# Gated masked cross-attention, two attention layers and a feed-forward block

A Trainium2 kernel in raw Bass, and a series of changes to it. Each change is traced through the code, then its result is given.

The kernel first projects Q, K and V for a gated, masked attention over 16 small heads, run one batch at a time by `gated_batch`, and adds the gated result to `x`. Two further attention layers follow; each runs `body` over 16 steps, with first and last bodies peeled and the middle ones in a loop, and a feed-forward block ends the program. Values are kept as a high part and a low part so that PE can multiply them in several passes: ACT, Pool or, in the feed-forward block, DVE makes the high part, and DVE or Pool subtracts it to get the low part. PE writes eight PSUM banks that change their use from phase to phase. Each engine has its own instruction stream, and counting semaphores raised by the instructions that use a bank or buffer order its reuse.

## The inputs

The reference program's inputs, by name, type and shape:

~~~text
x: float32 [4, 256, 256]
ctx_2048: float32 [4, 256, 256]
mask_BxS2_bf1: bool [4, 256]
L0_xattn_Wq: float32 [256, 256]
L0_xattn_Wk: float32 [256, 256]
L0_xattn_Wv: float32 [256, 256]
L0_xattn_Wo: float32 [256, 256]
L0_xattn_ln_gamma: float32 [256]
L0_xattn_ln_beta: float32 [256]
L0_xattn_gate: float32 [1]
L1_xattn_ln1_scale: float32 [256]
L1_xattn_ln1_offset: float32 [256]
L1_xattn_wq1: float32 [256, 2048]
L1_xattn_bq1: float32 [2048]
L1_xattn_wk1: float32 [256, 2048]
L1_xattn_bk1: float32 [2048]
L1_xattn_wv1: float32 [256, 2048]
L1_xattn_bv1: float32 [2048]
L1_xattn_wo1: float32 [2048, 256]
L1_xattn_bo1: float32 [256]
L1_xattn_bias_k1: float32 [1, 1, 16, 128]
L1_xattn_bias_v1: float32 [1, 1, 16, 128]
L1_xattn_ln2_scale: float32 [256]
L1_xattn_ln2_offset: float32 [256]
L1_xattn_wq2: float32 [256, 2048]
L1_xattn_bq2: float32 [2048]
L1_xattn_wk2: float32 [256, 2048]
L1_xattn_bk2: float32 [2048]
L1_xattn_wv2: float32 [256, 2048]
L1_xattn_bv2: float32 [2048]
L1_xattn_wo2: float32 [2048, 256]
L1_xattn_bo2: float32 [256]
L1_xattn_bias_k2: float32 [1, 1, 16, 128]
L1_xattn_bias_v2: float32 [1, 1, 16, 128]
L1_xattn_ln_mlp_scale: float32 [256]
L1_xattn_ln_mlp_offset: float32 [256]
L1_xattn_w_fc1: float32 [256, 1024]
L1_xattn_b_fc1: float32 [1024]
L1_xattn_w_fc2: float32 [1024, 256]
L1_xattn_b_fc2: float32 [256]
~~~

## The kernel

This version passes the check below. Parts that the changes do not touch are left out, as marked.

~~~python
from contextlib import ExitStack
import numpy as np
import concourse.bass as bass
from concourse import mybir
from concourse.alu_op_type import AluOpType as ALU
ACT = mybir.ActivationFunctionType
F32 = mybir.dt.float32
F32R = mybir.dt.float32r
U8 = mybir.dt.uint8
AX_X = mybir.AxisListType.X
P = 128
BATCH, SEQ, HID = 4, 256, 256
KT = HID // P
ROWS = BATCH * SEQ
RT = ROWS // P
HEADS = 16
EPS = 1e-5
HD0 = HID // HEADS
HG0 = 4
NG0 = HEADS // HG0
SCALE0 = float(HD0) ** -0.5
LAYERS = 2
HD = 128
GH = 2
GROUPS = HEADS // GH
GW = GH * HD
SCALE = float(HD) ** -0.5
TOK = SEQ + 1
KW = SEQ + 2
BWR = HEADS + 2
STEPS = 16
BODIES = HEADS * BATCH // STEPS
WO_LAG = 6
TAIL = 3
T_LAG0, PV_LAG0 = 3, 5
TAIL0 = 7
FF = 1024
FT = FF // P
C_V, C_Q, C_K, C_SMALL, C_O, C_BV, C_END = 0, 512, 1024, 1536, 1542, 2054, 2054 + 2 * GH * BWR
C_LN, C_GATE, C_B1, C_MASK, C_COLS = 0, 16, 17, 25, 29
C0_Q, C0_K, C0_V, C0_O, C0_END = 0, 1024, 2048, 2560, 3584
def first_body(j):
    return isinstance(j, int) and j == 0
def build_program(nc, x_rows, x_t, ctx_rows, ctx_t, mask_rows, cols, ident_in, w0, wg, bo18, w2, b2, out):
    with ExitStack() as ctx:
        def sb(name, shape, dt=F32, on=ctx):
            return on.enter_context(nc.sbuf_tensor(name, shape, dt))
        def sem(name):
            return ctx.enter_context(nc.semaphore(name))
        bank = [ctx.enter_context(nc.psum_tensor(f"bank{i}", [P, 512], F32)) for i in range(8)]
# ... lines 51 to 148 left out
        SPLITS = [("xt", 0), ("xt", ROWS), ("w0", C0_Q), ("w0", C0_Q + 512), ("xt", 512), ("xt", ROWS + 512)]
        def split_aps(what, c):
            if what == "xt":
                kt, r = divmod(c, ROWS)
                return xt_raw[:, c:c + 512], hH[:, kt, r:r + 512], hL[:, kt, r:r + 512]
            return w0raw[:, c:c + 512], w0H[:, c:c + 512], w0L[:, c:c + 512]
        def projected(i):
            return bank[4 + i % 4 if i < 8 else (4 + i) % 8]
        def v0_part(b, t, g):
            return v0[:, bass.ds(b * 2 + t, 1), g * HG0 * HD0:(g + 1) * HG0 * HD0].rearrange(
                "p t (j d) -> p (t j) d", j=HG0)
        def v0p_part(t, g, lo):
            v = v0p[t][:, g * HG0:(g + 1) * HG0, :]
            return bass.AP(tensor=v.tensor, offset=v.offset + lo * HD0,
                           ap=[list(v.ap[0]), [P + 2 * HD0, HG0], [1, HD0]])
        def step(k):
            return (k // 8) % 2, (k // 4) % 2, (k // 2) % 2, k % 2
        def projects_q(k, first):
            return k % 2 == (1 if first and k < 2 else 0)
        def outputs_at(k, first, last):
            if last and k >= 14:
                return {14: (8, 9), 15: (10, 11), 17: (12, 13), 18: (14, 15)}.get(k, ())
            return () if first and k < WO_LAG else (k - WO_LAG,)
        def value_bank(j, m):
            return bank[2] if first_body(j) and m in (1, 3) else bank[6]
        def gated_outputs_at(k, first):
            if k >= HEADS:
                return {17: (0, 1), 18: (2, 3), 19: (4, 5), 22: (6, 7)}.get(k, ())
            return (k - 5,) if 5 <= k < 13 and not first else ()
        def output_bank(m, last):
            return bank[4] if last and m >= 8 and m % 2 == 1 else bank[7]
        block = ctx.enter_context(nc.Block())
        @block.sync
        def _(sp):
# ... lines 183 to 195 left out
            sp.dma_start(stage[:, C_O:C_END], wg[0, :, C_O:C_END]).then_inc(d_wo, 16)
            sp.wait_ge(g_add, 2 * BATCH)
            sp.dma_start(bo[:, :, :], bo18).then_inc(d_bo, 16)
            sp.dma_start(w2raw[:, :], w2).then_inc(d_w2, 16)
# ... lines 200 to 210 left out
        def _(pe):
            def ln_transposes(n, half):
                pe.wait_ge(ln_xn, n * RT + 4 * half + 4)
                for kt in range(KT):
                    for i in range(4):
                        mm = pe.transpose(bank[2 * half + kt][:, i * P:(i + 1) * P], xn[:, 4 * half + i, kt * P:(kt + 1) * P],
                                          ident[:, :])
                    mm.then_inc(ln_tr, 1)
# ... lines 219 to 226 left out
            def project(i, c0, inH, inL):
                half, g = divmod(i % 8, NG0)
                dst = proj_bank(i)
                for kt in range(KT):
                    c = c0 + kt * 512 + g * P
                    r = slice(half * 512, half * 512 + 512)
                    mm = three_passes(pe, dst[:, :], (w0H[:, c:c + P], w0L[:, c:c + P]),
                                      (inH[:, kt, r], inL[:, kt, r]), kt == 0, kt == KT - 1)
                mm.then_inc(pj_mm, 1)
            pe.wait_ge(sp_lo, 4)
            for i in range(8):
# ... lines 238 to 249 left out
            for i in range(RT):
                dst = proj_bank(16 + i)
                for kt in range(KT):
                    c = C0_V + kt * HID
                    r = slice(i * P, i * P + P)
                    mm = three_passes(pe, dst[:, 0:HID], (anH[:, kt, r], anL[:, kt, r]),
                                      (w0H[:, c:c + HID], w0L[:, c:c + HID]), kt == 0, kt == KT - 1)
                mm.then_inc(pj_mm, 1)
            pe.wait_ge(c_lo, 5)
            pe.wait_ge(pj_lo, 16)
            pe.wait_ge(v0_cp, 6)
            def gated_batch(b, first=False, last=False):
                for k in range(HEADS + (TAIL0 if last else 0)):
                    if k < HEADS:
                        pe.wait_ge(g_qm, b * HEADS + k + 1)
                        if not (first and k < 2):
                            pe.wait_ge(g_max, b * HEADS + k - 1)
                        for qt in range(2):
                            lhs = q0m[:, k % 4, qt * P:(qt + 1) * P]
                            dst = bank[k % 2][:, qt * SEQ:(qt + 1) * SEQ]
                            pe.matmul(dst, lhs, k0H[:, k // HG0, bass.ds(b * SEQ, SEQ)], start=True, stop=False)
                            mm = pe.matmul(dst, lhs, k0L[:, k // HG0, bass.ds(b * SEQ, SEQ)], start=False, stop=True)
                        mm.then_inc(g_s, 1)
                    for c in gated_outputs_at(k, first):
                        g, qt = divmod(c, 2)
                        before = NG0 if k < HEADS else 0
                        pe.wait_ge(g_al, b * NG0 - before + g + 1)
                        q = slice(qt * P, (qt + 1) * P)
                        w = C0_O + g * HID
                        mm = three_passes(pe, bank[6 + qt][:, 0:HID], (a0H[:, g, q], a0L[:, g, q]),
                                          (w0H[:, w:w + HID], w0L[:, w:w + HID]), g == 0, g == NG0 - 1)
                        if g == NG0 - 1:
                            mm.then_inc(g_wo, 1)
                    m = k - PV_LAG0
                    if (m >= 0 or not first) and m < HEADS:
                        n, head = b * HEADS + m, m % HEADS
                        g = head // HG0
                        if head % HG0 == 0:
                            pe.wait_ge(vp_lo, b * NG0 + m // HG0 + 1)
                            if not (first and m < 2 * HG0):
                                pe.wait_ge(g_al, b * NG0 + m // HG0 - 1)
                        pe.wait_ge(g_ptl, n + 1)
                        for tt in range(2):
                            for i, src in enumerate((pt0H, pt0L)):
                                mm = pe.matmul(bank[4 + g % 2][:, 0:SEQ], v0p[tt][:, head, :],
                                               src[:, head % 2, tt * SEQ:(tt + 1) * SEQ],
                                               start=(head % HG0 == 0 and tt == 0 and i == 0),
                                               stop=(head % HG0 == HG0 - 1 and tt == 1 and i == 1))
                        mm.then_inc(g_pv, 1)
                    m = k - T_LAG0
                    if (m >= 0 or not first) and m < HEADS:
                        n = b * HEADS + m
                        pe.wait_ge(g_norm, n + 1)
                        if first and m < 2:
                            pe.wait_ge(v0_cp, 8)
                        else:
                            pe.wait_ge(g_ptl, n - 1)
                        for tt in range(2):
                            for qt in range(2):
                                mm = pe.transpose(bank[2 + m % 2][:, tt * SEQ + qt * P:tt * SEQ + (qt + 1) * P],
                                                  p0[:, m % 4, qt, tt * P:(tt + 1) * P], ident[:, :])
                        mm.then_inc(g_t, 1)
# ... lines 312 to 314 left out
            gated_batch(BATCH - 1, last=True)
            pe.wait_ge(g_add, 2 * BATCH)
            def weights(part, slot, c, n):
                o = {"v": 0, "q": 512, "k": 1024, "o": 1536}[part] + c
                return wH[slot][:, o:o + n], wL[slot][:, o:o + n]
            def project_v(L, j, m):
# ... lines 321 to 330 left out
                mm.then_inc(v_mm, 1)
            def project_qk(L, j, u, is_q):
                slot, bp, h = (u // 4) % 2, (u // 2) % 2, u % 2
                ready, free, done, to = (w_q, q_lo, q_mm, 4) if is_q else (w_k, k_lo, k_mm, 5)
                if is_q and u == 2 and first_body(j):
                    pe.wait_ge(ln_lo, (L + 1) * 4 + 4)
                if u % 4 == 0:
                    pe.wait_ge(ready, L * GROUPS + j * 2 + u // 4 + 1)
                if not (first_body(j) and u == 0):
                    pe.wait_ge(free, L * 32 + j * 8 + u)
                inH, inL = (hH, hL) if is_q else (ctxH, ctxL)
                r = slice(bp * 512, bp * 512 + 512)
                for kt in range(KT):
                    if is_q and u == 0 and first_body(j):
                        pe.wait_ge(ln_lo, (L + 1) * 4 + kt + 1)
                    mm = three_passes(pe, bank[to][:, :], weights("q" if is_q else "k", slot, kt * GW + h * HD, HD),
                                      (inH[:, kt, r], inL[:, kt, r]), kt == 0, kt == KT - 1)
                mm.then_inc(done, 1)
# ... lines 349 to 388 left out
            def output(L, j, m, last):
# ... lines 390 to 401 left out
                if bias:
                    rt = m - 8
                    pe.wait_ge(pbt_cp, L * 2 + rt // 4 + 1)
                    pe.matmul(dst, pbT[:, rt * P:(rt + 1) * P], bw[:, :], start=True, stop=False)
                pe.wait_ge(a_lo, L * 64 + j * STEPS + m // 4 * 4 + 3 + b)
# ... lines 407 to 420 left out
            def bias_token(L, half):
                pe.wait_ge(s_pb, L * 64 + 60 + 4 * half)
                pe.wait_ge(v_lo, L * 64 + 64)
                if half == 1:
                    pe.wait_ge(pbt_cp, L * 2 + 1)
                for i in range(4):
                    mm = pe.transpose(bank[6][0:BWR, i * P:(i + 1) * P], pb[:, 4 * half + i, :], ident[:, :])
                mm.then_inc(pbt_mm, 1)
            def body(L, j, first=False, last=False):
                for k in range(STEPS + (TAIL if last else 0)):
                    if first and k == 0:
                        project_qk(L, j, 1, projects_q(k, first))
                    if k < STEPS:
                        scores(L, j, k)
                    if first and k == 0:
                        ln_transposes(L + 1, 1)
                    if k < STEPS and not (first and k == 0) and not (last and k // 2 + 1 >= STEPS // 2):
                        project_qk(L, j, k // 2 + 1, projects_q(k, first))
                    if last and k in (13, 17):
                        bias_token(L, (k - 13) // 4)
                    if (k >= 2 or not first) and k - 2 < STEPS:
                        values(L, j, k - 2)
                    if k < STEPS and k % 8 == 0:
                        bias_product(L, j, k // 8)
                    if (k >= 1 or not first) and k - 1 < STEPS:
                        transposes(L, j, k - 1)
                    if k < STEPS and not (last and k + 4 >= STEPS):
                        project_v(L, j, k + 4)
                    for m in outputs_at(k, first, last):
                        output(L, j, m, last)
            pe.wait_ge(c_lo, 9)
# ... lines 452 to 491 left out
        def _(act):
            def load_table(func):
                act.activation(unread[:, :], prm[:, C_MASK:C_MASK + 1], func)
            def ln_sqrts(n, half):
                act.wait_ge(ln_agg, n * 4 + 2 * half + 2)
                h = slice(4 * half, 4 * half + 4)
                act.activation(ln_sd[:, h], ln_sd[:, h], ACT.Sqrt).then_inc(ln_sqrt, 1)
            def ln_his(n, half, kts=range(KT)):
                for kt in kts:
                    u = 2 * half + kt
                    act.wait_ge(ln_tr, n * 4 + u + 1)
                    if not (first_body(n) and half == 0):
                        act.wait_ge(ln_lo, n * 4 + u - 1)
                    act.nop(nofuse=True)
                    c = C_LN + n * 4 + kt
                    act.activation(ln_y[:, kt, :], bank[2 * half + kt][:, :], ACT.Identity, bias=prm[:, bass.ds(c + 2, 1)],
                                   scale=prm[:, bass.ds(c, 1)]).then_inc(ln_y_done, 1)
                    act.wait_ge(ln_y_done, n * 4 + u + 1)
                    dst = (anH if first_body(n) else hH)[:, kt, half * 512:half * 512 + 512]
                    act.activation(dst, ln_y[:, kt, :], ACT.Copy).then_inc(ln_hi, 1)
            def split_his(parts):
                for what, c in parts:
                    src, hi, _ = split_aps(what, c)
                    act.activation(hi, src, ACT.Copy).then_inc(sp_hi, 1)
            def project_hi(i):
                act.wait_ge(pj_mm, i + 1)
                half, g = divmod(i % 8, NG0)
                dst = (q0 if i < 8 else k0H)[:, g, half * 512:half * 512 + 512]
                act.activation(dst.bitcast(F32R), projected(i)[:, :], ACT.Copy).then_inc(pj_hi, 1)
            act.wait_ge(d_xt, 16)
            split_his(SPLITS[0:2])
# ... lines 523 to 533 left out
            for i in range(3, 6):
                project_hi(i)
            ln_his(0, 0)
            project_hi(6)
            project_hi(7)
            ln_his(0, 1)
            for i in range(8, 16):
                project_hi(i)
            act.activation(prm[:, C_GATE:C_GATE + 1], prm[:, C_GATE:C_GATE + 1], ACT.Tanh).then_inc(gate_t, 1)
            for i in range(16, 24):
                act.wait_ge(pj_mm, i + 1)
                act.activation(v0[:, i - 16, :], projected(i)[:, 0:HID], ACT.Copy).then_inc(v0_cp, 1)
            load_table(ACT.Exp)
            act.wait_ge(v0p_zero, 1)
            act.wait_ge(v0_cp, 8)
            def spread_v_hi(b, g):
                for t in range(2):
                    a = act.activation(v0p_part(t, g, 0), v0_part(b, t, g), ACT.Copy)
                a.then_inc(vp_hi, 1)
            def gated_batch(b, first=False, last=False):
                for k in range(HEADS + (TAIL0 if last else 0)):
                    m = k - T_LAG0
                    if (m >= 0 or not first) and m < HEADS:
                        n = b * HEADS + m
                        act.wait_ge(g_t, n + 1)
                        if not (first and m < 2):
                            act.wait_ge(g_pv, n - 1)
                        act.activation(pt0H[:, m % 2, :], bank[2 + m % 2][:, :], ACT.Copy).then_inc(g_pth, 1)
                    if k < HEADS:
                        n = b * HEADS + k
                        act.wait_ge(g_max, n + 1)
                        if not (first and k < 4):
                            act.wait_ge(g_t, n - 3)
                        for qt in range(2):
                            e = act.activation(p0[:, k % 4, qt, :], s0[:, k % 2, qt, :], ACT.Exp,
                                               bias=nb[:, k % 4, qt:qt + 1], scale=-1.0,
                                               accum_out=sm[:, k % 4, qt:qt + 1])
                        e.then_inc(g_exp, 1)
                    m = k - PV_LAG0
                    if (m >= 0 or not first) and m < HEADS and m % HG0 == HG0 - 1:
                        g = m // HG0
                        act.wait_ge(g_pv, b * HEADS + m + 1)
                        act.activation(a0H[:, g % NG0, :], bank[4 + g % 2][:, 0:SEQ], ACT.Copy).then_inc(g_ah, 1)
                    if last and k == 17:
                        ln_sqrts(1, 0)
                    if k % HG0 == 0 and k < HEADS and not (last and k == 12):
                        g = k // HG0 + 1
                        if not (first and g < NG0):
                            act.wait_ge(g_pv, b * HEADS + 4 * (g - NG0) + 4)
                        spread_v_hi(b + g // NG0, g % NG0)
            spread_v_hi(0, 0)
            gated_batch(0, first=True)
            with act.Fori(1, BATCH - 1) as b:
                gated_batch(b)
            gated_batch(BATCH - 1, last=True)
            def body(L, j, first=False, last=False):
                for k in range(STEPS + (TAIL if last else 0)):
                    if k < STEPS:
                        act.wait_ge(s_nb, L * 64 + j * STEPS + k + 1)
                        if not (first_body(j) and k < 2):
                            act.wait_ge(t_mm, L * 64 + j * STEPS + k - 1)
                            act.wait_ge(s_pb, L * 64 + j * STEPS + k - 1)
                        for qt in range(2):
                            e = act.activation(pr[:, k % 2, qt, :], bank[qt][:, 0:TOK], ACT.Exp,
                                               bias=nb[:, k % 2, qt:qt + 1], scale=SCALE,
                                               accum_out=sm[:, k % 2, qt:qt + 1])
                        e.then_inc(s_exp, 1)
                    if k < STEPS and not (last and k // 2 + 1 >= STEPS // 2):
                        project_qk_hi(L, j, k // 2 + 1, projects_q(k, first))
                    if first and k < KT:
                        ln_his(L + 1, 1, (k,))
                    if last and k in (13, 17):
                        i = (k - 13) // 4
                        act.wait_ge(pbt_mm, L * 2 + i + 1)
                        act.activation(pbT[:, i * 512:(i + 1) * 512], bank[6][0:BWR, :], ACT.Copy).then_inc(pbt_cp, 1)
                    if (k >= 2 or not first) and k - 2 < STEPS:
                        m = k - 2
                        _, _, h, b = step(m)
                        act.wait_ge(pv_mm, L * 64 + j * STEPS + m + 1)
                        act.activation(aH[:, (m // 4) % 2, h, b * SEQ:(b + 1) * SEQ], bank[3][:, 0:SEQ],
                                       ACT.Copy).then_inc(a_hi, 1)
                    if (k >= 1 or not first) and k - 1 < STEPS:
                        m = k - 1
                        act.wait_ge(t_mm, L * 64 + j * STEPS + m + 1)
                        act.activation(ptH[:, m % 2, :], bank[2][:, :], ACT.Copy).then_inc(pt_hi, 1)
                    if k < STEPS and not (last and k + 4 >= STEPS):
                        project_v_hi(L, j, k + 4)
                    if last and k == 15:
                        load_table(ACT.Sqrt)
                    if last and k == 17:
                        ln_sqrts(L + 2, 0)
            def project_v_hi(L, j, m):
                act.wait_ge(v_mm, L * 64 + j * STEPS + m + 1)
                act.activation(vH[:, (m // 4) % 2, m % 4, :], value_bank(j, m)[:, 0:GW], ACT.Copy).then_inc(v_hi, 1)
            def project_qk_hi(L, j, u, is_q):
                g, h = (u // 4) % 2, u % 2
                if is_q:
                    act.wait_ge(q_mm, L * 32 + j * 8 + u + 1)
                    act.activation(qH[:, u % 2, :], bank[4][:, :], ACT.Identity,
                                   bias=small[:, g, h:h + 1]).then_inc(q_hi, 1)
                else:
                    act.wait_ge(k_mm, L * 32 + j * 8 + u + 1)
                    act.activation(kH[:, u % 2, :, 0:SEQ], bank[5][:, :].rearrange("p (b t) -> p b t", b=2),
                                   ACT.Identity, bias=small[:, g, 2 + h:3 + h]).then_inc(k_hi, 1)
            with act.Fori(0, LAYERS) as L:
                project_v_hi(L, 0, 0)
                ln_his(L + 1, 0)
                project_v_hi(L, 0, 1)
                ln_sqrts(L + 1, 1)
                project_qk_hi(L, 0, 0, False)
                load_table(ACT.Exp)
                project_v_hi(L, 0, 2)
                project_v_hi(L, 0, 3)
                project_qk_hi(L, 0, 0, True)
                body(L, 0, first=True)
                with act.Fori(1, BODIES - 1) as j:
                    body(L, j)
                body(L, BODIES - 1, last=True)
            ln_his(LAYERS + 1, 0)
            ln_sqrts(LAYERS + 1, 1)
            for i in range(2 * FT):
                if i == 4:
                    ln_his(LAYERS + 1, 1)
                f = i % FT
                act.wait_ge(f1_mm, i + 1)
# ... lines 659 to 663 left out
        def _(dve):
            def ln_stats(n, r, src):
                st = ln_st[:, r, :] if isinstance(r, int) else ln_st[:, r, :].rearrange("p r s -> p (r s)")
                dve.bn_stats(st, src).then_inc(ln_stat, 1)
            def ln_vars(n, half):
                h = slice(4 * half, 4 * half + 4)
                dve.wait_ge(ln_stat, n * RT + 4 * half + 4)
                dve.nop(nofuse=True)
                for r in range(4 * half, 4 * half + 4):
                    ag = dve.bn_aggr(ln_mv[:, r, :], ln_st[:, r, :])
                ag.then_inc(ln_agg, 1)
                dve.wait_ge(ln_agg, n * 4 + 2 * half + 1)
                dve.tensor_scalar(ln_sd[:, h], ln_mv[:, h, 1], EPS, None, ALU.add).then_inc(ln_agg, 1)
            def ln_norms(n, half, src):
                h = slice(4 * half, 4 * half + 4)
                dve.wait_ge(ln_sqrt, n * 2 + half + 1)
                dve.reciprocal(ln_rs[:, h], ln_sd[:, h]).then_inc(ln_rcp, 1)
                dve.wait_ge(ln_rcp, n * 2 + half + 1)
                for r in range(4 * half, 4 * half + 4):
                    dve.tensor_scalar(xn[:, r, :], src[:, r, :], ln_mv[:, r, 0:1], ln_rs[:, r:r + 1],
                                      ALU.subtract, ALU.mult).then_inc(ln_xn, 1)
            def ln_los(n, half, kts=range(KT)):
                H, Lo = (anH, anL) if first_body(n) else (hH, hL)
                for kt in kts:
                    dve.wait_ge(ln_hi, n * 4 + 2 * half + kt + 1)
                    r = slice(half * 512, half * 512 + 512)
                    dve.tensor_tensor(Lo[:, kt, r], ln_y[:, kt, :], as_f32(H[:, kt, r]),
                                      ALU.subtract).then_inc(ln_lo, 1)
            def split_los(parts, n0):
                for n, (what, c) in enumerate(parts):
                    src, hi, lo = split_aps(what, c)
                    dve.wait_ge(sp_hi, n0 + n + 1)
                    dve.tensor_tensor(lo, src, as_f32(hi), ALU.subtract).then_inc(sp_lo, 1)
            def project_lo(i):
                half, g = divmod(i % 8, NG0)
                r = slice(half * 512, half * 512 + 512)
                dve.wait_ge(pj_hi, i + 1)
                if i < 8:
                    dve.tensor_tensor(q0[64:P, g, r], projected(i)[64:P, :], q0[64:P, g, r],
                                      ALU.subtract).then_inc(pj_lo, 1)
                else:
                    dve.tensor_tensor(k0L[:, g, r], projected(i)[:, :], as_f32(k0H[:, g, r]),
                                      ALU.subtract).then_inc(pj_lo, 1)
# ... lines 707 to 709 left out
            for r in range(RT):
                ln_stats(0, r, c_rows[:, r, :])
                if r == 3:
                    ln_vars(0, 0)
                    project_lo(0)
            ln_vars(0, 1)
            ln_norms(0, 0, c_rows)
            project_lo(1)
            project_lo(2)
            ln_norms(0, 1, c_rows)
            for i in range(3, 6):
                project_lo(i)
            ln_los(0, 0)
            project_lo(6)
            project_lo(7)
            ln_los(0, 1)
            for i in range(8, 16):
                project_lo(i)
            dve.wait_ge(d_mask, 16)
            dve.tensor_copy(maskb[:, :], mask8[:, :]).then_inc(mask_s, 1)
            dve.wait_ge(mask_s, 1)
            dve.tensor_scalar(maskb[:, :], maskb[:, :], 1.0, 3.0e38, ALU.subtract, ALU.mult).then_inc(mask_s, 1)
            dve.wait_ge(mask_s, 2)
            dve.tensor_scalar(maskb[:, :], maskb[:, :], 10.0, None, ALU.mult).then_inc(mask_ready, 1)
            dve.wait_ge(mask_ready, 1)
            dve.wait_ge(d_x, 16)
            dve.wait_ge(gate_t, 1)
            dve.wait_ge(v0_cp, 8)
            def spread_v_lo(b, g):
                dve.wait_ge(vp_hi, b * NG0 + g + 1)
                for t in range(2):
                    a = dve.tensor_tensor(v0p_part(t, g, 1), v0_part(b, t, g), as_f32(v0p_part(t, g, 0)), ALU.subtract)
                a.then_inc(vp_lo, 1)
            def final_stats(rt):
                dve.wait_ge(g_add, rt + 1)
                dve.nop(nofuse=True)
                ln_stats(1, bass.ds(rt, 1), x[:, bass.ds(rt, 1), :].rearrange("p r c -> p (r c)"))
            def gated_batch(b, first=False, last=False):
                if not first:
                    dve.wait_ge(g_max, b * HEADS)
                dve.tensor_copy(maskc[:, :], maskb[:, bass.ds(b * SEQ, SEQ)]).then_inc(mk_cp, 1)
                dve.wait_ge(mk_cp, b + 1)
                for k in range(HEADS + (TAIL0 if last else 0)):
                    if k < HEADS:
                        n = b * HEADS + k
                        dve.wait_ge(g_s, n + 1)
                        if not (first and k < 2):
                            dve.wait_ge(g_exp, n - 1)
                        dve.nop(nofuse=True)
                        for qt in range(2):
                            t = dve.tensor_tensor_reduce(
# ... lines 761 to 785 left out
                    for c in gated_outputs_at(k if k >= HEADS else k - 1, first):
                        qt = c - 6
                        if qt < 0:
                            continue
                        rt = (b * 2 - 2 if k < HEADS else b * 2) + qt
                        dve.wait_ge(g_wo, rt + 1)
                        dve.scalar_tensor_tensor(x[:, bass.ds(rt, 1), :].rearrange("p r c -> p (r c)"),
                                                 bank[6 + qt][:, 0:HID], prm[:, C_GATE:C_GATE + 1],
                                                 x[:, bass.ds(rt, 1), :].rearrange("p r c -> p (r c)"),
                                                 ALU.mult, ALU.add).then_inc(g_add, 1)
                        if last and k >= HEADS:
                            final_stats(rt)
                    if k in (14, 15) and not first:
                        final_stats(b * 2 - 2 + k - 14)
                    if last and k == 16:
                        ln_vars(1, 0)
                    if last and k == 18:
                        ln_norms(1, 0, x)
            spread_v_lo(0, 0)
            gated_batch(0, first=True)
# ... lines 806 to 808 left out
            ln_vars(1, 1)
            def project_v_lo(L, j, m):
                dve.wait_ge(v_hi, L * 64 + j * STEPS + m + 1)
                s = (m // 4) % 2
                dve.tensor_tensor(vL[:, s, m % 4, :], value_bank(j, m)[:, 0:GW], as_f32(vH[:, s, m % 4, :]),
                                  ALU.subtract).then_inc(v_lo, 1)
            def project_qk_lo(L, j, u, is_q):
                g, h = (u // 4) % 2, u % 2
                if is_q:
                    dve.wait_ge(q_hi, L * 32 + j * 8 + u + 1)
                    dve.scalar_tensor_tensor(qL[:, u % 2, :], bank[4][:, :], small[:, g, h:h + 1],
                                             as_f32(qH[:, u % 2, :]), ALU.add, ALU.subtract).then_inc(q_lo, 1)
                else:
                    dve.wait_ge(k_hi, L * 32 + j * 8 + u + 1)
                    dve.scalar_tensor_tensor(kL[:, u % 2, :, 0:SEQ], bank[5][:, :].rearrange("p (b t) -> p b t", b=2),
                                             small[:, g, 2 + h:3 + h], as_f32(kH[:, u % 2, :, 0:SEQ]),
                                             ALU.add, ALU.subtract).then_inc(k_lo, 1)
            def add_output(L, j, m, last):
                rt = (m // 4) % 2 * 4 + m % 4
                dve.wait_ge(o_mm, L * 64 + j * STEPS + m + 1)
                dve.tensor_tensor(x[:, rt, :], output_bank(m, last)[:, 0:HID], x[:, rt, :], ALU.add).then_inc(x_add, 1)
                if last and m >= 8:
                    dve.wait_ge(x_add, L * 64 + j * STEPS + m + 1)
                    ln_stats(L + 2, rt, x[:, rt, :])
            def body(L, j, first=False, last=False):
                for k in range(STEPS + (TAIL + 1 if last else 0)):
                    if k < STEPS:
                        dve.wait_ge(s_mm, L * 64 + j * STEPS + k + 1)
                        for qt in range(2):
                            t = dve.tensor_reduce(mx[:, k % 2, qt:qt + 1], bank[qt][:, 0:TOK], AX_X, ALU.max)
                        t.then_inc(s_max, 1)
                        dve.wait_ge(s_max, L * 64 + j * STEPS + k + 1)
                        dve.tensor_scalar(nb[:, k % 2, :], mx[:, k % 2, :], -SCALE, None,
                                          ALU.mult).then_inc(s_nb, 1)
                    if (k + 3 < STEPS or not last) and not (first and k == 0):
                        project_v_lo(L, j, k + 3)
                    for m in outputs_at(k - 1, first, last):
                        add_output(L, j, m, last)
                    if last and k == 18:
                        ln_norms(L + 2, 0, x)
                    if k < STEPS:
                        dve.wait_ge(s_exp, L * 64 + j * STEPS + k + 1)
                        dve.reciprocal(rs[:, k % 2, :], sm[:, k % 2, :]).then_inc(s_rs, 1)
                    if k < STEPS and k % 8 == 0:
                        dve.wait_ge(bw_mm, L * GROUPS + j * 2 + k // 8 + 1)
                        other = bo[:, L, :] if first and k == 0 else bw[:, :]
                        dve.tensor_tensor(bw[:, :], bank[7][0:BWR, 0:HID], other, ALU.add).then_inc(bw_add, 1)
                    if k < STEPS and not (last and k // 2 + 1 >= STEPS // 2):
                        project_qk_lo(L, j, k // 2 + 1, projects_q(k, first))
                    if first and k < KT:
                        ln_los(L + 1, 1, (k,))
                    if (k >= 2 or not first) and k - 2 < STEPS:
                        m = k - 2
                        _, _, h, b = step(m)
                        dve.wait_ge(a_hi, L * 64 + j * STEPS + m + 1)
                        t = slice(b * SEQ, (b + 1) * SEQ)
                        dve.tensor_tensor(aL[:, (m // 4) % 2, h, t], bank[3][:, 0:SEQ],
                                          as_f32(aH[:, (m // 4) % 2, h, t]), ALU.subtract).then_inc(a_lo, 1)
                    if (k >= 1 or not first) and k - 1 < STEPS:
                        m = k - 1
                        dve.wait_ge(pt_hi, L * 64 + j * STEPS + m + 1)
                        dve.tensor_tensor(ptL[:, m % 2, :], bank[2][:, :], as_f32(ptH[:, m % 2, :]),
                                          ALU.subtract).then_inc(pt_lo, 1)
                    if last and k == 16:
                        ln_vars(L + 2, 0)
            dve.wait_ge(d_bo, 16)
            with dve.Fori(0, LAYERS) as L:
                project_v_lo(L, 0, 0)
                ln_los(L + 1, 0)
                project_v_lo(L, 0, 1)
                ln_norms(L + 1, 1, x)
                project_qk_lo(L, 0, 0, False)
                project_v_lo(L, 0, 2)
                project_v_lo(L, 0, 3)
                project_qk_lo(L, 0, 0, True)
                body(L, 0, first=True)
                with dve.Fori(1, BODIES - 1) as j:
# ... lines 886 to 907 left out
        def _(pool):
            def split(src, hi, lo, count, hi_sem, lo_sem):
                pool.tensor_scalar(hi, src, 1.0, 1.0, ALU.mult, ALU.mult).then_inc(hi_sem, 1)
                pool.wait_ge(hi_sem, count)
                pool.nop(nofuse=True)
                return pool.tensor_tensor(lo, src, as_f32(hi), ALU.subtract).then_inc(lo_sem, 1)
            pool.wait_ge(d_w0, 16)
            pool.nop(nofuse=True)
# ... lines 916 to 920 left out
            for i in range(4):
                kt, r = divmod(i * 512, ROWS)
                split(ct_raw[:, i * 512:(i + 1) * 512], ctxH[:, kt, r:r + 512], ctxL[:, kt, r:r + 512],
                      i + 6, c_hi, c_lo)
            pool.wait_ge(pj_mm, 8)
            pool.nop(nofuse=True)
            for t in range(2):
                z = pool.memset(as_f32(v0p[t]), 0.0)
            z.then_inc(v0p_zero, 1)
            def masked_q(b, k):
                pool.tensor_tensor(q0m[:, k % 4, :], q0[:, k // HG0, bass.ds(b * SEQ, SEQ)],
                                   prm[:, C_MASK + k % HG0:C_MASK + k % HG0 + 1].to_broadcast([P, SEQ]),
                                   ALU.mult).then_inc(g_qm, 1)
            def gated_batch(b, first=False, last=False):
                for k in range(HEADS + (1 if last else 0)):
                    if k < HEADS and not (last and k + 2 >= HEADS):
                        if not (first and k < 2):
                            pool.wait_ge(g_s, b * HEADS + k - 1)
                            pool.nop(nofuse=True)
                        masked_q(b + (k + 2) // HEADS, (k + 2) % HEADS)
                    m = k - 1
                    if m >= 0 or not first:
                        pool.wait_ge(g_rs, b * HEADS + m + 1)
                        pool.nop(nofuse=True)
                        for qt in range(2):
                            t = pool.tensor_scalar(p0[:, m % 4, qt, :], p0[:, m % 4, qt, :], rs[:, m % 4, qt:qt + 1],
                                                   1.0, ALU.mult, ALU.mult)
                        t.then_inc(g_norm, 1)
            def split_v(n, g):
                pool.wait_ge(d_wa, n * 16 + 16)
                pool.nop(nofuse=True)
                pool.tensor_copy(small[:, g, :], stage[:, C_SMALL:C_O])
                split(stage[:, C_SMALL + 4:C_O], kbH[:, g, :], kbL[:, g, :], n * 6 + 1, w_hi, w_hi_b)
                split(stage[:, C_V:C_Q], wH[g][:, 0:512], wL[g][:, 0:512], n * 6 + 2, w_hi, w_v)
            def split_q(n, g):
                split(stage[:, C_Q:C_K], wH[g][:, 512:1024], wL[g][:, 512:1024], n * 6 + 3, w_hi, w_q)
            def split_k(n, g):
                split(stage[:, C_K:C_SMALL], wH[g][:, 1024:1536], wL[g][:, 1024:1536], n * 6 + 4, w_hi, w_k)
            def split_o(n, g):
                pool.wait_ge(d_wo, n * 16 + 16)
                pool.nop(nofuse=True)
                pool.tensor_tensor(bv[:, :], stage[:, C_BV:C_BV + GH * BWR], stage[:, C_BV + GH * BWR:C_END],
                                   ALU.subtract).then_inc(bv_d, 1)
                pool.wait_ge(bv_d, n + 1)
                pool.nop(nofuse=True)
                split(bv[:, :], bvH[:, g, :], bvL[:, g, :], n * 6 + 5, w_hi, w_hi_b)
                split(stage[:, C_O:C_BV], wH[g][:, 1536:2048], wL[g][:, 1536:2048], n * 6 + 6, w_hi, w_o)
            pool.wait_ge(sp_lo, 6)
            pool.wait_ge(pj_lo, 8)
            pool.nop(nofuse=True)
            masked_q(0, 0)
            masked_q(0, 1)
            gated_batch(0, first=True)
            with pool.Fori(1, BATCH - 1) as b:
                gated_batch(b)
            gated_batch(BATCH - 1, last=True)
            split_v(0, 0)
            split_q(0, 0)
            split_k(0, 0)
            split_o(0, 0)
            pool.wait_ge(g_add, 2 * BATCH)
            pool.nop(nofuse=True)
            pool.memset(pb[:, :, HEADS:BWR], 1.0).then_inc(pb_ones, 1)
            def key_bias(L, j, u):
                g, h = (u // 4) % 2, u % 2
                pool.wait_ge(w_hi_b, L * GROUPS * 2 + j * 4 + (u // 4) * 2 + 1)
                pool.nop(nofuse=True)
                if not (first_body(j) and u < 2):
                    pool.wait_ge(s_mm, L * 64 + j * STEPS + 2 * (u - 1))
# ... lines 990 to 995 left out
            def body(L, j, first=False, last=False):
                for k in range(STEPS):
                    if k % 2 == 0 and not (last and k // 2 + 1 >= STEPS // 2):
                        key_bias(L, j, k // 2 + 1)
                    slot, bp, h, b = step(k)
                    pool.wait_ge(s_rs, L * 64 + j * STEPS + k + 1)
                    pool.nop(nofuse=True)
                    for qt in range(2):
                        t = pool.tensor_scalar(pr[:, k % 2, qt, :], pr[:, k % 2, qt, :], rs[:, k % 2, qt:qt + 1], 1.0,
                                               ALU.mult, ALU.mult)
                    t.then_inc(s_norm, 1)
                    pool.wait_ge(s_norm, L * 64 + j * STEPS + k + 1)
                    pool.nop(nofuse=True)
                    rt = (bp * 2 + b) * 2
                    head = j * 4 + slot * 2 + h
                    pool.tensor_copy(pb[:, rt:rt + 2, bass.ds(head, 1)], pr[:, k % 2, :, SEQ:TOK]).then_inc(s_pb, 1)
                    g = k // 8
                    n = L * GROUPS + j * 2 + g + 1
                    if k % 8 == 0:
                        split_v(n, (g + 1) % 2)
                    if k % 8 == 1:
                        split_q(n, (g + 1) % 2)
                    if k % 8 == 2:
                        split_k(n, (g + 1) % 2)
                    if k % 8 == 6:
                        split_o(n, (g + 1) % 2)
# ... lines 1022 to 1091 left out
def kernel(**inputs):
# ... lines 1093 to 1096 left out
    for name, a in _layout(inputs).items():
        a = np.ascontiguousarray(a)
        arrays[name] = a
        args[name] = nc.dram_tensor(name, a.shape, mybir.dt.from_np(a.dtype), kind="ExternalInput").ap()
    out = nc.dram_tensor("out", (ROWS, HID), F32, kind="ExternalOutput").ap()
# ... lines 1102 to 1105 left out
~~~

## The check

Each version is built for the chip and then run in the instruction-level simulator with its race detector on. The run must end, and the outputs must be finite and agree with the reference within bounds. A version can fail by a data race (a PSUM bank conflict among them), a semaphore race, a deadlock, NaN or inf, wrong values, a read of memory that it has not written, or a refusal by the build. The simulator fills memory that was never written with NaN and refuses most reads of bytes that still belong to an earlier tile.

## Change 1, to the kernel above

This one passes the check and is taken as given; a later change starts from it.

~~~diff
--- before.py
+++ after.py
@@ -163,8 +163,6 @@
                            ap=[list(v.ap[0]), [P + 2 * HD0, HG0], [1, HD0]])
         def step(k):
             return (k // 8) % 2, (k // 4) % 2, (k // 2) % 2, k % 2
-        def projects_q(k, first):
-            return k % 2 == (1 if first and k < 2 else 0)
         def outputs_at(k, first, last):
             if last and k >= 14:
                 return {14: (8, 9), 15: (10, 11), 17: (12, 13), 18: (14, 15)}.get(k, ())
@@ -300,9 +298,7 @@
                     if (m >= 0 or not first) and m < HEADS:
                         n = b * HEADS + m
                         pe.wait_ge(g_norm, n + 1)
-                        if first and m < 2:
-                            pe.wait_ge(v0_cp, 8)
-                        else:
+                        if not (first and m < 2):
                             pe.wait_ge(g_ptl, n - 1)
                         for tt in range(2):
                             for qt in range(2):
@@ -428,14 +424,12 @@
                 mm.then_inc(pbt_mm, 1)
             def body(L, j, first=False, last=False):
                 for k in range(STEPS + (TAIL if last else 0)):
-                    if first and k == 0:
-                        project_qk(L, j, 1, projects_q(k, first))
                     if k < STEPS:
                         scores(L, j, k)
                     if first and k == 0:
                         ln_transposes(L + 1, 1)
-                    if k < STEPS and not (first and k == 0) and not (last and k // 2 + 1 >= STEPS // 2):
-                        project_qk(L, j, k // 2 + 1, projects_q(k, first))
+                    if k < STEPS and not (last and k // 2 + 1 >= STEPS // 2):
+                        project_qk(L, j, k // 2 + 1, k % 2 == 0)
                     if last and k in (13, 17):
                         bias_token(L, (k - 13) // 4)
                     if (k >= 2 or not first) and k - 2 < STEPS:
@@ -599,7 +593,7 @@
                                                accum_out=sm[:, k % 2, qt:qt + 1])
                         e.then_inc(s_exp, 1)
                     if k < STEPS and not (last and k // 2 + 1 >= STEPS // 2):
-                        project_qk_hi(L, j, k // 2 + 1, projects_q(k, first))
+                        project_qk_hi(L, j, k // 2 + 1, k % 2 == 0)
                     if first and k < KT:
                         ln_his(L + 1, 1, (k,))
                     if last and k in (13, 17):
@@ -641,9 +635,9 @@
                 project_v_hi(L, 0, 1)
                 ln_sqrts(L + 1, 1)
                 project_qk_hi(L, 0, 0, False)
-                load_table(ACT.Exp)
                 project_v_hi(L, 0, 2)
                 project_v_hi(L, 0, 3)
+                load_table(ACT.Exp)
                 project_qk_hi(L, 0, 0, True)
                 body(L, 0, first=True)
                 with act.Fori(1, BODIES - 1) as j:
@@ -740,10 +734,6 @@
                 for t in range(2):
                     a = dve.tensor_tensor(v0p_part(t, g, 1), v0_part(b, t, g), as_f32(v0p_part(t, g, 0)), ALU.subtract)
                 a.then_inc(vp_lo, 1)
-            def final_stats(rt):
-                dve.wait_ge(g_add, rt + 1)
-                dve.nop(nofuse=True)
-                ln_stats(1, bass.ds(rt, 1), x[:, bass.ds(rt, 1), :].rearrange("p r c -> p (r c)"))
             def gated_batch(b, first=False, last=False):
                 if not first:
                     dve.wait_ge(g_max, b * HEADS)
@@ -793,10 +783,9 @@
                                                  bank[6 + qt][:, 0:HID], prm[:, C_GATE:C_GATE + 1],
                                                  x[:, bass.ds(rt, 1), :].rearrange("p r c -> p (r c)"),
                                                  ALU.mult, ALU.add).then_inc(g_add, 1)
-                        if last and k >= HEADS:
-                            final_stats(rt)
-                    if k in (14, 15) and not first:
-                        final_stats(b * 2 - 2 + k - 14)
+                        dve.wait_ge(g_add, rt + 1)
+                        dve.nop(nofuse=True)
+                        ln_stats(1, bass.ds(rt, 1), x[:, bass.ds(rt, 1), :].rearrange("p r c -> p (r c)"))
                     if last and k == 16:
                         ln_vars(1, 0)
                     if last and k == 18:
@@ -854,7 +843,7 @@
                         other = bo[:, L, :] if first and k == 0 else bw[:, :]
                         dve.tensor_tensor(bw[:, :], bank[7][0:BWR, 0:HID], other, ALU.add).then_inc(bw_add, 1)
                     if k < STEPS and not (last and k // 2 + 1 >= STEPS // 2):
-                        project_qk_lo(L, j, k // 2 + 1, projects_q(k, first))
+                        project_qk_lo(L, j, k // 2 + 1, k % 2 == 0)
                     if first and k < KT:
                         ln_los(L + 1, 1, (k,))
                     if (k >= 2 or not first) and k - 2 < STEPS:
@@ -965,17 +954,17 @@
                 pool.nop(nofuse=True)
                 split(bv[:, :], bvH[:, g, :], bvL[:, g, :], n * 6 + 5, w_hi, w_hi_b)
                 split(stage[:, C_O:C_BV], wH[g][:, 1536:2048], wL[g][:, 1536:2048], n * 6 + 6, w_hi, w_o)
+            split_v(0, 0)
             pool.wait_ge(sp_lo, 6)
             pool.wait_ge(pj_lo, 8)
             pool.nop(nofuse=True)
             masked_q(0, 0)
             masked_q(0, 1)
+            split_q(0, 0)
             gated_batch(0, first=True)
             with pool.Fori(1, BATCH - 1) as b:
                 gated_batch(b)
             gated_batch(BATCH - 1, last=True)
-            split_v(0, 0)
-            split_q(0, 0)
             split_k(0, 0)
             split_o(0, 0)
             pool.wait_ge(g_add, 2 * BATCH)
~~~

## Change 2, on top of change 1

~~~diff
--- before.py
+++ after.py
@@ -255,7 +255,7 @@
                 mm.then_inc(pj_mm, 1)
             pe.wait_ge(c_lo, 5)
             pe.wait_ge(pj_lo, 16)
-            pe.wait_ge(v0_cp, 6)
+            pe.wait_ge(v0_cp, 8)
             def gated_batch(b, first=False, last=False):
                 for k in range(HEADS + (TAIL0 if last else 0)):
                     if k < HEADS:
~~~

The change raises the count that PE waits for on `v0_cp`, ahead of the gated batches, from 6 to 8. Two things are to be checked: whether ACT can make all eight `v0` copies without anything that PE issues after this wait, and whether the wait covers the last reads of every bank that the gated batches write.

ACT's copies for `i` = 16 to 23 wait with `act.wait_ge(pj_mm, i + 1)`, which is 17 to 24. PE's `for i in range(RT)` loop issues projections 16 to 23, each ending in `mm.then_inc(pj_mm, 1)`, ahead of the changed wait. They lie on eight different banks, so none of them has to wait for another's copy. In the version it starts from, PE already stands here for six copies, so all that ACT issues before those needs nothing later from PE. Copies seven and eight add only the waits for 23 and 24, both already supplied. The circle cannot close.

The gated batches write `bank[k % 2]`, `bank[2 + m % 2]`, `bank[4 + g % 2]` and `bank[6 + qt]`, all eight banks. The K projections' last reads are DVE's subtracts, covered by `pe.wait_ge(pj_lo, 16)`. The V projections' reads are the copies from banks 4, 5, 6, 7, 0, 1, 2 and 3, one increment each, so `v0_cp` 8 covers every bank.

Verdict: it passes the check.

Result: the version passed the check.

## Change 3, to the kernel above

~~~diff
--- before.py
+++ after.py
@@ -434,8 +434,8 @@
                         scores(L, j, k)
                     if first and k == 0:
                         ln_transposes(L + 1, 1)
-                    if k < STEPS and not (first and k == 0) and not (last and k // 2 + 1 >= STEPS // 2):
-                        project_qk(L, j, k // 2 + 1, projects_q(k, first))
+                    if k < STEPS and not (last and k // 2 + 1 >= STEPS // 2):
+                        project_qk(L, j, k // 2 + 1, k % 2 == 0)
                     if last and k in (13, 17):
                         bias_token(L, (k - 13) // 4)
                     if (k >= 2 or not first) and k - 2 < STEPS:
~~~

The change lets PE's in-loop `project_qk` call run at the first step too and chooses Q by `k % 2 == 0`, while the separate call ahead of `scores` stays. Two things are to be checked: whether PE's increments of `k_mm` and `q_mm` match one for one what `project_qk_hi` waits for, and whether bank 5 is written only after `project_qk_lo` has read its previous contents.

In the first body at `k` = 0 PE runs the separate call, which is K for `u` = 1, and after `scores` the loop's call, which is Q for `u` = 1. At `k` = 1 the test `k % 2 == 0` is false and `k // 2 + 1` is still 1, so K for `u` = 1 runs a second time. ACT and DVE still use `projects_q` and take K once and Q once. `q_mm` therefore matches, but in layer 0 `k_mm` goes to 2 and then 3, and ACT's wait of 3 for `u` = 2 is met by the repeat.

The repeat is guarded by `pe.wait_ge(free, L * 32 + j * 8 + u)`, which asks for `k_lo` 1. DVE raised that for `u` = 0, before the body. The bank's `u` = 1 contents are read at `k` = 0 by ACT's `project_qk_hi`, behind its `Exp`, and then by DVE, which only afterwards makes `k_lo` 2. PE's write of bank 5 is thus unordered with ACT's read, a data race at `k` = 1, before the surplus `k_mm` misleads ACT at `k` = 3.

Verdict: it fails with a data race.

Result: the version failed with a data race.

~~~text
PsumBankConflict: PSUM bank conflict (core 0): PE WRITE(bank5) and the earlier Activation READ(bank5) both use PSUM bank 5, partitions 0-31, and nothing orders them: the earlier instruction is Activation instruction #299 and engine PE is only synchronized with Activation instructions through #298. Two engines may not access one 2048-byte PSUM bank within the same 32-partition quadrant at the same time, reads included and whether or not their bytes overlap (here partitions 0-127 on Activation and 0-127 on PE): the bank is one single-ported RAM per partition and the hardware does not arbitrate. On trn2 the NEFF runs to completion and NRT reports TRAINIUM_NC_ERROR_TYPE_PSUM_COLLISION (NRT_EXEC_COMPLETED_WITH_ERR, code 1004), a colliding read can return corrupted data and a colliding Activation or DVE write is mostly dropped; measured for every pairing of a PE write, an Activation read or write and a DVE read or write in one block, clean across quadrants and across banks. Order the two with a semaphore wait, or put them on different banks. (neuron-cc's scheduler fences such pairs, in a pass concourse does not run; Tile serializes the accesses to each PSUM bank.)
[cut]
~~~

## Change 4, on top of change 2

~~~diff
--- before.py
+++ after.py
@@ -725,6 +725,8 @@
             dve.tensor_scalar(maskb[:, :], maskb[:, :], 1.0, 3.0e38, ALU.subtract, ALU.mult).then_inc(mask_s, 1)
             dve.wait_ge(mask_s, 2)
             dve.tensor_scalar(maskb[:, :], maskb[:, :], 10.0, None, ALU.mult).then_inc(mask_ready, 1)
+            for i in range(10, 16):
+                project_lo(i)
             dve.wait_ge(mask_ready, 1)
             dve.wait_ge(d_x, 16)
             dve.wait_ge(gate_t, 1)
@@ -734,6 +736,10 @@
                 for t in range(2):
                     a = dve.tensor_tensor(v0p_part(t, g, 1), v0_part(b, t, g), as_f32(v0p_part(t, g, 0)), ALU.subtract)
                 a.then_inc(vp_lo, 1)
+            def final_stats(rt):
+                dve.wait_ge(g_add, rt + 1)
+                dve.nop(nofuse=True)
+                ln_stats(1, bass.ds(rt, 1), x[:, bass.ds(rt, 1), :].rearrange("p r c -> p (r c)"))
             def gated_batch(b, first=False, last=False):
                 if not first:
                     dve.wait_ge(g_max, b * HEADS)
@@ -783,9 +789,10 @@
                                                  bank[6 + qt][:, 0:HID], prm[:, C_GATE:C_GATE + 1],
                                                  x[:, bass.ds(rt, 1), :].rearrange("p r c -> p (r c)"),
                                                  ALU.mult, ALU.add).then_inc(g_add, 1)
-                        dve.wait_ge(g_add, rt + 1)
-                        dve.nop(nofuse=True)
-                        ln_stats(1, bass.ds(rt, 1), x[:, bass.ds(rt, 1), :].rearrange("p r c -> p (r c)"))
+                        if last and k >= HEADS:
+                            final_stats(rt)
+                    if k in (14, 15) and not first:
+                        final_stats(b * 2 - 2 + k - 14)
                     if last and k == 16:
                         ln_vars(1, 0)
                     if last and k == 18:
~~~

The change adds a DVE loop calling `project_lo` for 10 to 15 after the mask arithmetic, keeps the earlier loop over 8 to 15, and moves row statistics into `final_stats` at later steps. Two things are to be checked: whether each `projected(i)` bank still holds its K projection whenever `project_lo(i)` reads it, and whether `final_stats` covers every row before `ln_vars` reads `ln_st`.

For `i` = 8 to 15, `projected(i)` and `projected(i + 8)` name the same bank: `i` = 10 and `i` = 18 both give bank 6. The earlier loop reads all eight K projections and brings `pj_lo` to 16. PE's V loop, issued even before `pe.wait_ge(pj_lo, 16)`, refills these banks with projections 16 to 23.

The added `project_lo(10)` waits for `pj_hi` 11, which ACT raised on copying K projection 10. Between the loops DVE waits only on `d_mask` and `mask_s`, and its wait for `v0_cp` 8 comes after the added loop. Nothing orders this read of bank 6 against PE's matmuls for V projection 18 in columns 0 to 255. That is a data race on the bank, and V values there would also spoil `k0L`.

`final_stats` takes rows 0 to 3 in batches 1 and 2, rows 4 and 5 at `k` = 14 and 15 of the last batch, and 6 and 7 at `k` = 22. `ln_vars(1, 0)` waits for `ln_stat` 12 and `ln_vars(1, 1)` for 16, so that place holds.

Verdict: it fails with a data race.

Result: the version failed with a data race.

~~~text
PsumBankConflict: PSUM bank conflict (core 0): DVE READ(bank6) and the earlier PE WRITE(bank6) both use PSUM bank 6, partitions 0-31, and nothing orders them: the earlier instruction is PE instruction #130 and engine DVE is only synchronized with PE instructions through #112. Two engines may not access one 2048-byte PSUM bank within the same 32-partition quadrant at the same time, reads included and whether or not their bytes overlap (here partitions 0-127 on PE and 0-127 on DVE): the bank is one single-ported RAM per partition and the hardware does not arbitrate. On trn2 the NEFF runs to completion and NRT reports TRAINIUM_NC_ERROR_TYPE_PSUM_COLLISION (NRT_EXEC_COMPLETED_WITH_ERR, code 1004), a colliding read can return corrupted data and a colliding Activation or DVE write is mostly dropped; measured for every pairing of a PE write, an Activation read or write and a DVE read or write in one block, clean across quadrants and across banks. Order the two with a semaphore wait, or put them on different banks. (neuron-cc's scheduler fences such pairs, in a pass concourse does not run; Tile serializes the accesses to each PSUM bank.)
[cut]
~~~

## Change 5, to the kernel above

This one passes the check and is taken as given; later changes start from it.

~~~diff
--- before.py
+++ after.py
@@ -167,7 +167,7 @@
             return k % 2 == (1 if first and k < 2 else 0)
         def outputs_at(k, first, last):
             if last and k >= 14:
-                return {14: (8, 9), 15: (10, 11), 17: (12, 13), 18: (14, 15)}.get(k, ())
+                return {14: (8,), 15: (9, 10), 16: (11,), 17: (12, 13), 18: (14, 15)}.get(k, ())
             return () if first and k < WO_LAG else (k - WO_LAG,)
         def value_bank(j, m):
             return bank[2] if first_body(j) and m in (1, 3) else bank[6]
@@ -540,16 +540,19 @@
             for i in range(8, 16):
                 project_hi(i)
             act.activation(prm[:, C_GATE:C_GATE + 1], prm[:, C_GATE:C_GATE + 1], ACT.Tanh).then_inc(gate_t, 1)
-            for i in range(16, 24):
-                act.wait_ge(pj_mm, i + 1)
-                act.activation(v0[:, i - 16, :], projected(i)[:, 0:HID], ACT.Copy).then_inc(v0_cp, 1)
-            load_table(ACT.Exp)
-            act.wait_ge(v0p_zero, 1)
-            act.wait_ge(v0_cp, 8)
             def spread_v_hi(b, g):
                 for t in range(2):
                     a = act.activation(v0p_part(t, g, 0), v0_part(b, t, g), ACT.Copy)
                 a.then_inc(vp_hi, 1)
+            for i in range(16, 24):
+                act.wait_ge(pj_mm, i + 1)
+                act.activation(v0[:, i - 16, :], projected(i)[:, 0:HID], ACT.Copy).then_inc(v0_cp, 1)
+                if i == 17:
+                    load_table(ACT.Exp)
+                    act.wait_ge(v0p_zero, 1)
+                    act.wait_ge(v0_cp, 2)
+                    spread_v_hi(0, 0)
+            act.wait_ge(v0_cp, 8)
             def gated_batch(b, first=False, last=False):
                 for k in range(HEADS + (TAIL0 if last else 0)):
                     m = k - T_LAG0
@@ -581,7 +584,6 @@
                         if not (first and g < NG0):
                             act.wait_ge(g_pv, b * HEADS + 4 * (g - NG0) + 4)
                         spread_v_hi(b + g // NG0, g % NG0)
-            spread_v_hi(0, 0)
             gated_batch(0, first=True)
             with act.Fori(1, BATCH - 1) as b:
                 gated_batch(b)
@@ -600,8 +602,8 @@
                         e.then_inc(s_exp, 1)
                     if k < STEPS and not (last and k // 2 + 1 >= STEPS // 2):
                         project_qk_hi(L, j, k // 2 + 1, projects_q(k, first))
-                    if first and k < KT:
-                        ln_his(L + 1, 1, (k,))
+                    if first and k == 1:
+                        ln_his(L + 1, 1, (1,))
                     if last and k in (13, 17):
                         i = (k - 13) // 4
                         act.wait_ge(pbt_mm, L * 2 + i + 1)
@@ -618,6 +620,8 @@
                         act.activation(ptH[:, m % 2, :], bank[2][:, :], ACT.Copy).then_inc(pt_hi, 1)
                     if k < STEPS and not (last and k + 4 >= STEPS):
                         project_v_hi(L, j, k + 4)
+                    if first and k == 0:
+                        ln_his(L + 1, 1, (0,))
                     if last and k == 15:
                         load_table(ACT.Sqrt)
                     if last and k == 17:
@@ -723,14 +727,16 @@
             project_lo(6)
             project_lo(7)
             ln_los(0, 1)
-            for i in range(8, 16):
-                project_lo(i)
+            project_lo(8)
+            project_lo(9)
             dve.wait_ge(d_mask, 16)
             dve.tensor_copy(maskb[:, :], mask8[:, :]).then_inc(mask_s, 1)
             dve.wait_ge(mask_s, 1)
             dve.tensor_scalar(maskb[:, :], maskb[:, :], 1.0, 3.0e38, ALU.subtract, ALU.mult).then_inc(mask_s, 1)
             dve.wait_ge(mask_s, 2)
             dve.tensor_scalar(maskb[:, :], maskb[:, :], 10.0, None, ALU.mult).then_inc(mask_ready, 1)
+            for i in range(10, 16):
+                project_lo(i)
             dve.wait_ge(mask_ready, 1)
             dve.wait_ge(d_x, 16)
             dve.wait_ge(gate_t, 1)
@@ -827,7 +833,9 @@
                 rt = (m // 4) % 2 * 4 + m % 4
                 dve.wait_ge(o_mm, L * 64 + j * STEPS + m + 1)
                 dve.tensor_tensor(x[:, rt, :], output_bank(m, last)[:, 0:HID], x[:, rt, :], ALU.add).then_inc(x_add, 1)
-                if last and m >= 8:
+            def final_rows(L, j, ms):
+                for m in ms:
+                    rt = m - 8
                     dve.wait_ge(x_add, L * 64 + j * STEPS + m + 1)
                     ln_stats(L + 2, rt, x[:, rt, :])
             def body(L, j, first=False, last=False):
@@ -840,10 +848,12 @@
                         dve.wait_ge(s_max, L * 64 + j * STEPS + k + 1)
                         dve.tensor_scalar(nb[:, k % 2, :], mx[:, k % 2, :], -SCALE, None,
                                           ALU.mult).then_inc(s_nb, 1)
-                    if (k + 3 < STEPS or not last) and not (first and k == 0):
+                    if (k + 3 < STEPS or not last) and not (first and k < 2):
                         project_v_lo(L, j, k + 3)
                     for m in outputs_at(k - 1, first, last):
                         add_output(L, j, m, last)
+                    if last and k > 14:
+                        final_rows(L, j, outputs_at(k - 1, first, last))
                     if last and k == 18:
                         ln_norms(L + 2, 0, x)
                     if k < STEPS:
@@ -853,10 +863,14 @@
                         dve.wait_ge(bw_mm, L * GROUPS + j * 2 + k // 8 + 1)
                         other = bo[:, L, :] if first and k == 0 else bw[:, :]
                         dve.tensor_tensor(bw[:, :], bank[7][0:BWR, 0:HID], other, ALU.add).then_inc(bw_add, 1)
+                    if first and k == 1:
+                        ln_los(L + 1, 1, (0,))
                     if k < STEPS and not (last and k // 2 + 1 >= STEPS // 2):
                         project_qk_lo(L, j, k // 2 + 1, projects_q(k, first))
-                    if first and k < KT:
-                        ln_los(L + 1, 1, (k,))
+                    if first and k == 1:
+                        ln_los(L + 1, 1, (1,))
+                    if first and k == 0:
+                        project_v_lo(L, j, 4)
                     if (k >= 2 or not first) and k - 2 < STEPS:
                         m = k - 2
                         _, _, h, b = step(m)
@@ -869,7 +883,7 @@
                         dve.wait_ge(pt_hi, L * 64 + j * STEPS + m + 1)
                         dve.tensor_tensor(ptL[:, m % 2, :], bank[2][:, :], as_f32(ptH[:, m % 2, :]),
                                           ALU.subtract).then_inc(pt_lo, 1)
-                    if last and k == 16:
+                    if last and k == 17:
                         ln_vars(L + 2, 0)
             dve.wait_ge(d_bo, 16)
             with dve.Fori(0, LAYERS) as L:
~~~

## Change 6, on top of change 5

~~~diff
--- before.py
+++ after.py
@@ -584,6 +584,7 @@
                         if not (first and g < NG0):
                             act.wait_ge(g_pv, b * HEADS + 4 * (g - NG0) + 4)
                         spread_v_hi(b + g // NG0, g % NG0)
+            spread_v_hi(0, 0)
             gated_batch(0, first=True)
             with act.Fori(1, BATCH - 1) as b:
                 gated_batch(b)
@@ -601,9 +602,9 @@
                                                accum_out=sm[:, k % 2, qt:qt + 1])
                         e.then_inc(s_exp, 1)
                     if k < STEPS and not (last and k // 2 + 1 >= STEPS // 2):
-                        project_qk_hi(L, j, k // 2 + 1, projects_q(k, first))
-                    if first and k == 1:
-                        ln_his(L + 1, 1, (1,))
+                        project_qk_hi(L, j, k // 2 + 1, k % 2 == 0)
+                    if first and k < KT:
+                        ln_his(L + 1, 1, (k,))
                     if last and k in (13, 17):
                         i = (k - 13) // 4
                         act.wait_ge(pbt_mm, L * 2 + i + 1)
@@ -620,8 +621,6 @@
                         act.activation(ptH[:, m % 2, :], bank[2][:, :], ACT.Copy).then_inc(pt_hi, 1)
                     if k < STEPS and not (last and k + 4 >= STEPS):
                         project_v_hi(L, j, k + 4)
-                    if first and k == 0:
-                        ln_his(L + 1, 1, (0,))
                     if last and k == 15:
                         load_table(ACT.Sqrt)
                     if last and k == 17:
~~~

The change adds a `spread_v_hi(0, 0)` call before the gated batches, makes ACT choose Q in `project_qk_hi` by `k % 2 == 0`, and moves `ln_his` for half 1 earlier in the step. Two things are to be checked: whether each `vp_hi` count still stands for the part that `spread_v_lo` reads, and whether ACT's Q and K order lets the waits of PE and DVE all be met.

In the version it starts from, ACT calls `spread_v_hi(0, 0)` inside the copy loop at `i == 17`, which raises `vp_hi` to 1. The added call stands behind `act.wait_ge(v0_cp, 8)`, writes the same `v0p_part(t, 0, 0)` bytes again and raises `vp_hi` to 2. DVE passes its own wait for `v0_cp` 8 and then, in `spread_v_lo(0, 0)`, waits for `vp_hi` 1, which the call in the loop has met. Its subtract reads those bytes of `v0p[0]` while ACT's second write of them is unordered: a data race. The duplicate rewrites equal values, but the count is now one ahead, so `spread_v_lo(0, 1)` is released by 2 before its own high part is written.

The second place holds a later fault. In the first body at `k` = 0 ACT takes Q, while DVE still takes K and waits for `k_hi` 2. ACT makes that at `k` = 1, behind its wait for `s_nb` 2, which DVE raises only at its own `k` = 1. That circle lies after the gated batches, so the race is met first.

Verdict: it fails with a data race.

Result: the version failed with a data race.

~~~text
RaceCondition: Single-core race (core 0)
READ(hH) without proper synchronization with prior op WRITE(hH) which is Activation instruction #46, but this READ is only synchronized with Activation instructions through #45.
Prior Instruction I-4319 : ACT Activation wait:S[v0_cp]>=8 out=[dt.float32r@hH_set:[[2048, 128], [160, 4], [1, 16]]] in=[dt.float32@v0_set:[[2048, 128], [1, 64]], 0, 1, 0] func=ActivationFunctionType.Copy 
Current Instruction I-5885 : DVE TensorTensor wait:S[vp_hi]>=1 out=[dt.float32r@hH_set+16:[[2048, 128], [160, 4], [1, 16]]] in=[dt.float32@v0_set:[[2048, 128], [1, 64]], dt.float32@hH_set:[[2048, 128], [160, 4], [1, 16]]] op=AluOpType.subtract 
~~~
